# A change to a kernel

A Trainium2 kernel in raw Bass. Each change is traced through the code before it is run; then its result is given, and at the end why.

## The inputs

The reference program's inputs, by name, type and shape:

~~~text
x: float32 [3125, 96]
src: int32 [100000]
dst: int32 [100000]
edge_attr_16: float32 [100000, 16]
L0_gnn_bias1: float32 [96]
L0_gnn_bias2: float32 [96]
L0_gnn_gamma: float32 [96]
L0_gnn_beta: float32 [96]
L1_gnn_W_self1: float32 [96, 96]
L1_gnn_W_neigh1: float32 [96, 96]
L1_gnn_b1: float32 [96]
L1_gnn_W_self2: float32 [96, 96]
L1_gnn_W_neigh2: float32 [96, 96]
L1_gnn_b2: float32 [96]
L2_gnn_W1: float32 [96, 96]
L2_gnn_att_src1: float32 [96]
L2_gnn_att_dst1: float32 [96]
L2_gnn_b1: float32 [96]
L2_gnn_W2: float32 [96, 96]
L2_gnn_att_src2: float32 [96]
L2_gnn_att_dst2: float32 [96]
L2_gnn_b2: float32 [96]
L2_gnn_gn_weight: float32 [96]
L2_gnn_gn_bias: float32 [96]
L2_gnn_gn_mean_scale: float32 [96]
~~~

## The kernel

This version passes the check below. Parts that the changes do not touch are left out, as marked.

~~~python
from collections import namedtuple
from contextlib import ExitStack, contextmanager
import concourse.bass as bass
from concourse import mybir
F32, F16 = mybir.dt.float32, mybir.dt.float16
I32 = mybir.dt.int32
ALU = mybir.AluOpType
ACT = mybir.ActivationFunctionType
AX = mybir.AxisListType.X
P = 128
N = 3125
E = 100000
C = 96
# ... lines 14 to 16 left out
G = 5
NG = NT // G
# ... lines 19 to 23 left out
WT = 5
# ... lines 25 to 37 left out
QUAD = 4
# ... lines 39 to 69 left out
def semaphores(nc, k, phase, names):
    held = namedtuple(phase, names)(*[nc.alloc_semaphore(f"{phase}_{n}") for n in names.split()])
    k.held.extend(held)
    return held
# ... lines 74 to 87 left out
def load_windows(nc, k, d, eng, engine, load, keys, windows, landed):
    for at in range(0, len(windows), QUAD):
        some = windows[at:at + QUAD]
        _, starts = nc.values_load_multi_w_load_instructions(
# ... lines 92 to 96 left out
def build_adjacency(nc, k, d, c):
    def sb(name, shape, dt):
        return c.enter_context(nc.sbuf_tensor(name, shape, dt))
# ... lines 100 to 145 left out
    block = c.enter_context(nc.Block())
# ... lines 147 to 163 left out
    def _(sp):
        for part, array in zip((dst[0:EVEN, :], dst[EVEN:EP, :]), pieces(d.dst)):
            sp.dma_start(part, array).then_inc(dst_in, 16)
        sp.wait_ge(pads_ready, 3)
        sp.dma_start(d.keys[:, 0:LEAD], pads[:, :, 0:LEAD]).then_inc(keys_out, 16)
        sp.dma_start(d.keys[:, LEAD + E:KEYS], pads[:, :, LEAD:LEAD + WE]).then_inc(keys_out, 16)
        sp.wait_ge(codes_ready, 1)
        for part, array in zip((code_f[0:EVEN, :], code_f[EVEN:EP, :]), pieces(d.keys[1, LEAD:LEAD + E])):
            sp.dma_start(array, part).then_inc(keys_out, 16)
        sp.wait_ge(keys_out, key_writes)
        sp.wait_ge(starts_ready, 1)
        for load in range(len(LOADS)):
            if load >= 2:
                sp.wait_ge(keys_turned, load - 1)
            windows = range(FIRST[load], FIRST[load + 1])
            load_windows(nc, k, d, sp, mybir.EngineType.SP, load, window_keys,
                         windows[:len(windows) // 2] if load < 2 else windows, window_in[load])
        sp.wait_ge(x_in, 32)
        sp.wait_ge(flag_ready, 1)
        again = sp.value_load(missed, min_val=0, max_val=1)
        with sp.If(again):
            sp.dma_start(g_row_f, d.keys[0, LEAD:LEAD + E].rearrange("(p f) -> p f", p=EP)).then_inc(g_keys_in, 16)
            sp.dma_start(g_code, d.keys[1, LEAD:LEAD + E].rearrange("(p f) -> p f", p=EP)).then_inc(g_keys_in, 16)
            sp.wait_ge(g_keys_in, 32)
    @block.gpsimd
    def _(pool):
        chain = Chain(pool, pool_chain)
        pool.iota(bound[:, :], pattern=[[1, NW]], base=0, channel_multiplier=0,
                  allow_small_or_imprecise_dtypes=True).then_inc(iotas, 1)
        chain(pool.memset(k.ident[:, :], 0.0))
        pool.affine_select(out=k.ident[:, :], in_=k.ident[:, :], compare_op=ALU.not_equal, fill=1.0,
                           base=0, pattern=[[-1, P]], channel_multiplier=1).then_inc(idents, 1)
        pool.iota(own[:, :], pattern=[[CODES // 2 * QUAD, MOST // QUAD], [0, WT], [CODES // 2, QUAD]], base=0,
                  channel_multiplier=0, allow_small_or_imprecise_dtypes=True).then_inc(iotas, 1)
        pool.iota(rows_iota[:, :], pattern=[[1, P]], base=0, channel_multiplier=0,
                  allow_small_or_imprecise_dtypes=True).then_inc(iotas, 1)
        chain(pool.iota(codes_iota[:, :], pattern=[[1, CODES + 2]], base=0, channel_multiplier=0,
                        allow_small_or_imprecise_dtypes=True))
        pool.tensor_scalar(codes_iota[:, :], codes_iota[:, :], HALF, None, ALU.mult).then_inc(iotas, 1)
        pool.wait_ge(idents, 1)
        pool.tensor_copy(k.ident_h[:, :], k.ident[:, :]).then_inc(idents, 1)
        pool.tensor_scalar(k.loops_h[:, :], k.ident[:, :], UNIT, None, ALU.mult)
        pool.memset(zeros[:, :], 0.0).then_inc(idents, 1)
    @block.vector
    def _(dve):
        chain = Chain(dve, dve_chain)
# ... lines 210 to 248 left out
        def hot(load, q):
            h, first = q % 2, (q - quads(load)[0]) * QUAD * WT
# ... lines 251 to 308 left out
    def _(pe):
# ... lines 310 to 317 left out
        def turn(load):
# ... lines 319 to 323 left out
            for b in range(WT):
                last = nc.tensor.transpose(out[:, :, b, :], window_keys[0:rows, load % 2, b * P:(b + 1) * P], k.ident[0:rows, 0:rows])
# ... lines 326 to 385 left out
    def _(act):
        for part, array in zip((src[0:EVEN, :], src[EVEN:EP, :]), pieces(d.src)):
            act.dma_start(part, array).then_inc(src_in, 16)
        act.preload_act_table(ACT.Copy)
        act.wait_ge(dst_in, 32)
        nc.scalar.activation(dst_scaled, dst, ACT.Copy, scale=HALF * NT).then_inc(scaled_ready, 1)
        act.wait_ge(rows_ready, 1)
        nc.scalar.activation(row_f, row_i, ACT.Copy).then_inc(rows_f_ready, 1)
# ... lines 394 to 420 left out
        chain = Chain(act, act_chain)
        of = [load for load in range(len(LOADS)) for q in quads(load)]
# ... lines 423 to 425 left out
        for p in range(PAIRS):
# ... lines 427 to 431 left out
            nc.scalar.activation(k.ADJ[:, :, 2 * p * W:2 * (p + 1) * W].rearrange("p t (b o) -> p t b o", o=W),
                                 counts_of(2 * (p % HELD), 2), ACT.Copy, scale=UNIT).then_inc(stored, 1)
# ... lines 434 to 436 left out
            if 0 <= t < NT:
                chain(nc.scalar.activation(centred, k.X[:, t, :], ACT.Copy, scale=1.0 / C, accum_out=k.mean0[:, t:t + 1]))
# ... lines 439 to 445 left out
        with act.If(again):
            act.sem_inc(g_stored, 1)
            with act.Fori(0, NW) as w:
                act.wait_ge(g_window_done, w + 1)
                nc.scalar.activation(k.ADJ[:, :, bass.ds(w * W, W)].unsqueeze(2),
                                     counts_of(0, 1), ACT.Copy, scale=UNIT).then_inc(g_stored, 1)
# ... lines 452 to 461 left out
def tiles(ap, g, n=G):
    return ap[:, g * n:(g + 1) * n, :] if isinstance(g, int) else ap[:, bass.ds(g * n, n), :]
def group(ap, g):
    return ap[:, g * G:(g + 1) * G]
# ... lines 466 to 469 left out
def part(k, q, g):
    return tiles(k.Y, g)[:, :, q * C:(q + 1) * C]
def pe_aggregate(k, nc, pe, s, y_ready, reads, cols, after):
    def product(j, i):
        return nc.tensor.matmul(k.ps[:, j % G, 0:cols], k.ADJ[:, i, j * P:(j + 1) * P], k.Y[:, i, 0:cols],
                                start=i == 0, stop=i == NT - 1)
    for g in range(NG):
        pe.wait_ge(y_ready, g + 1)
        for j in range(G):
            for i in range(g * G, (g + 1) * G):
                last = product(j, i)
            if g == NG - 1:
                last.then_inc(s.summed, 1)
    for j in range(NT):
        if j >= G:
            pe.wait_ge(s.emptied, (j + 1 - G) * reads)
            for i in range(NT):
                last = product(j, i)
# ... lines 488 to 491 left out
def unscaled(nc, k, factor, g):
    return nc.vector.scalar_tensor_tensor(out=tiles(k.H, g), in0=tiles(k.H, g), scalar=1 / (SCALE * UNIT), in1=across(group(factor, g)),
                                          op0=ALU.mult, op1=ALU.mult)
def act_high(nc, k, g, high):
    nc.scalar.activation(part(k, 0, g), tiles(k.H, g), ACT.Copy, scale=SCALE).then_inc(high, 1)
def dve_low(nc, k, dve, g, high, y_ready):
    dve.wait_ge(high, g + 1)
    nc.vector.scalar_tensor_tensor(out=part(k, 1, g), in0=tiles(k.H, g), scalar=SCALE, in1=part(k, 0, g), op0=ALU.mult,
                                   op1=ALU.subtract).then_inc(y_ready, 1)
def dve_centre(nc, k, dve, chain, g, centred):
    mean = group(k.s1, g)
    chain(dve.tensor_reduce(mean, tiles(k.X, g), axis=AX, op=ALU.add))
    chain(dve.tensor_scalar(mean, mean, 1.0 / C, None, ALU.mult))
    dve.tensor_tensor(tiles(k.H, g), tiles(k.X, g), across(mean), ALU.subtract).then_inc(centred, 1)
def act_square(nc, k, act, g, centred, squared, read):
# ... lines 507 to 509 left out
    nc.scalar.activation(k.T2[:, g % 2, :, :], tiles(k.H, g), ACT.Square).then_inc(squared, 1)
def dve_square_sum(k, dve, g, squared, read):
    dve.wait_ge(squared, g + 1)
    dve.tensor_reduce(group(k.s2, g), k.T2[:, g % 2, :, :], axis=AX, op=ALU.add).then_inc(read, 1)
def dve_normalise(nc, k, dve, chain, read, variance, deviation, done, factor=None, high=None, y_ready=None):
# ... lines 515 to 520 left out
    for g in range(NG):
        nc.vector.scalar_tensor_tensor(out=tiles(k.H, g), in0=tiles(k.H, g), scalar=0.0, in1=across(group(k.s2, g)),
# ... lines 523 to 536 left out
def load_rows(sp, loads, done):
    for to, of in loads:
# ... lines 539 to 541 left out
def convolutions(nc, k, d, c, block):
    s = semaphores(nc, k, "c1", "chain vectors centred clipped root value high "
                   "y_ready summed emptied in_clipped in_root h_ready sums_ready centred_h squared_h squares_ready "
                   "var_h dev_h scaled affine gated")
    u = semaphores(nc, k, "c2", "value high y_ready summed emptied centred squared read variance deviation normal next_high next_y")
# ... lines 547 to 550 left out
    def _(sp):
        load_rows(sp, [(bias, d.bias1), (gamma, d.gamma), (beta, d.beta), (bias2, d.bias2)], s.vectors)
        sp.wait_ge(s.vectors, 4 * 16)
    @block.vector
    def _(dve):
        chain = Chain(dve, s.chain)
        chain(dve.tensor_scalar(k.clipped[:, 0, :], k.out_deg[:, :], 1.0, None, ALU.max))
        dve.tensor_tensor(k.clipped[:, 1, :], k.clipped[:, 0, :], k.var0[:, :], ALU.mult).then_inc(s.clipped, 1)
        for g in range(NG):
            dve.tensor_tensor(tiles(k.H, g), tiles(k.X, g), across(group(k.mean0, g)), ALU.subtract).then_inc(s.centred, 1)
# ... lines 561 to 564 left out
        for g in range(NG):
            nc.vector.scalar_tensor_tensor(out=tiles(k.H, g), in0=tiles(k.H, g), scalar=0.0,
                                           in1=across(group(k.roots[:, 1, :], g)),
# ... lines 568 to 571 left out
        chain(nc.vector.scalar_tensor_tensor(out=k.dis[:, :], in0=k.out_deg[:, :], scalar=1.0, in1=k.out_norm,
                                             op0=ALU.min, op1=ALU.mult))
        def degrees(g):
            dve.wait_ge(s.emptied, 2 * G * (g + 1))
            chain(dve.tensor_scalar(group(k.in_deg, g), group(k.in_deg, g), 1.0, None, ALU.max))
            dve.reciprocal(group(k.inv_deg, g), group(k.in_deg, g)).then_inc(s.in_clipped, 1)
        def finish(g):
            dve.wait_ge(s.in_root, g + 1)
            chain(dve.reciprocal(group(k.in_norm, g), group(k.in_norm, g)))
            chain(unscaled(nc, k, k.in_norm, g))
            dve.tensor_tensor(tiles(k.H, g), tiles(k.H, g), down(bias[:, :], G), ALU.add).then_inc(s.h_ready, 1)
        dve.wait_ge(s.vectors, 4 * 16)
        for j in range(NT):
            dve.wait_ge(s.summed, j + 1)
            add_parts(nc, k, tiles(k.H, j, 1), j % G).then_inc(s.emptied, 1)
# ... lines 587 to 594 left out
        for g in range(NG):
            dve.tensor_tensor(tiles(k.H, g), tiles(k.H, g), down(mean[:, :], G), ALU.subtract).then_inc(s.centred_h, 1)
# ... lines 597 to 601 left out
        def scaled(g):
            dve.tensor_tensor(tiles(k.H, g), tiles(k.H, g), down(scale[:, :], G), ALU.mult).then_inc(s.scaled, 1)
        scaled(0)
        for g in range(NG):
# ... lines 606 to 608 left out
            dve.tensor_tensor(tiles(k.H, g), tiles(k.H, g), down(beta[:, :], G), ALU.add).then_inc(s.affine, 1)
# ... lines 610 to 612 left out
        def residual(g):
            dve.wait_ge(u.emptied, G * (g + 1))
            chain(unscaled(nc, k, k.in_norm, g))
            chain(dve.tensor_tensor(tiles(k.X, g), tiles(k.X, g), tiles(k.H, g), ALU.add))
# ... lines 617 to 619 left out
        for j in range(NT):
            dve.wait_ge(u.summed, j + 1)
            add_parts(nc, k, tiles(k.H, j, 1), j % G).then_inc(u.emptied, 1)
# ... lines 623 to 627 left out
    def _(pool):
        for g in range(NG):
            pool.wait_ge(s.gated, g + 1)
            pool.tensor_tensor(tiles(k.H, g), tiles(k.H, g), across(group(k.out_norm, g)), ALU.mult).then_inc(u.value, 1)
    @block.scalar
    def _(act):
        act.wait_ge(s.clipped, 1)
        nc.scalar.activation(k.roots[:, :, :], k.clipped[:, :, :], ACT.Sqrt).then_inc(s.root, 1)
        for g in range(NG):
            act.wait_ge(s.value, g + 1)
            act_high(nc, k, g, s.high)
        for g in range(NG):
            act.wait_ge(s.in_clipped, g + 1)
            nc.scalar.activation(group(k.in_norm, g), group(k.in_deg, g), ACT.Sqrt).then_inc(s.in_root, 1)
        for g in range(NG):
            act.wait_ge(s.centred_h, g + 1)
            nc.scalar.activation(tiles(k.T, g), tiles(k.H, g), ACT.Square).then_inc(s.squared_h, 1)
        act.wait_ge(s.var_h, 1)
        nc.scalar.activation(shift[:, :], scale[:, :], ACT.Sqrt).then_inc(s.dev_h, 1)
        for g in range(NG):
            act.wait_ge(s.affine, g + 1)
            nc.scalar.activation(tiles(k.H, g), tiles(k.H, g), ACT.Sigmoid).then_inc(s.gated, 1)
        for g in range(NG):
            act.wait_ge(u.value, g + 1)
            act_high(nc, k, g, u.high)
        for g in range(NG):
            act_square(nc, k, act, g, u.centred, u.squared, u.read)
        act_deviation(nc, k, act, u.variance, u.deviation)
        for g in range(NG):
            act.wait_ge(u.normal, g + 1)
            act_high(nc, k, g, u.next_high)
    @block.tensor
    def _(pe):
        def column_sums(j):
            if j % G == G - 2 and j > G:
                pe_column_sums(nc, k, pe, s.h_ready, k.H, sums, j // G - 1)
        pe_aggregate(k, nc, pe, s, s.y_ready, 2, ONE + 1, column_sums)
        pe_column_sums(nc, k, pe, s.h_ready, k.H, sums, NG - 1).then_inc(s.sums_ready, 1)
        for g in range(NG):
            last = pe_column_sums(nc, k, pe, s.squared_h, k.T, squares, g)
        last.then_inc(s.squares_ready, 1)
        pe_aggregate(k, nc, pe, u, u.y_ready, 1, ONE, lambda j: None)
def sage(nc, k, d, c, block):
    names = "high summed emptied scaled_a agg_ready turned copied product added "
    s = semaphores(nc, k, "sg1", names + "chain inputs parts_ready total_ready bound bound_root weights relu")
    u = semaphores(nc, k, "sg2", names + "y_ready biased centred squared read variance deviation normal stored x_stored")
# ... lines 674 to 682 left out
    k.residual_stored, k.x_stored, k.h_ready = u.stored, u.x_stored, u.normal
    TURNED, PRODUCT = 5, 6
    @block.sync
    def _(sp):
        sp.dma_start(w1[:, 0:C], d.W_neigh1).then_inc(s.inputs, 16)
        sp.dma_start(w1[:, C:2 * C], d.W_self1).then_inc(s.inputs, 16)
        sp.dma_start(b1_column[:, :], d.b1.rearrange("(f a) -> f a", a=1)).then_inc(s.inputs, 16)
        load_rows(sp, [(b1, d.b1), (b2, d.b2)], s.inputs)
        sp.dma_start(w2[:, 0:C], d.W_neigh2).then_inc(s.inputs, 16)
        sp.dma_start(w2[:, C:2 * C], d.W_self2).then_inc(s.inputs, 16)
        sp.wait_ge(u.added, NT)
        sp.dma_start(d.kept_x, k.X).then_inc(u.x_stored, 16)
        for g in range(NG):
            sp.wait_ge(u.normal, g + 1)
            sp.dma_start(tiles(d.residual, g), tiles(k.H, g)).then_inc(u.stored, 16)
        sp.wait_ge(s.inputs, 7 * 16)
    @block.vector
    def _(dve):
        chain = Chain(dve, s.chain)
# ... lines 702 to 712 left out
        dve.tensor_scalar(w1[:, :], w1[:, :], size[0:C, 2:3], None, ALU.mult).then_inc(s.weights, 1)
        dve.tensor_scalar(w2[:, :], w2[:, :], size[0:C, 1:2], None, ALU.mult).then_inc(s.weights, 1)
        def mean_of(j, v):
            out = A[:, j % 3, :]
            dve.wait_ge(v.summed, j + 1)
            if j >= 3:
                dve.wait_ge(v.turned, j - 2)
# ... lines 720 to 722 left out
        def output_1(j):
            dve.wait_ge(s.product, j + 1)
# ... lines 725 to 734 left out
        def output_2(j):
            dve.wait_ge(u.product, j + 1)
# ... lines 737 to 751 left out
    def _(act):
        act.wait_ge(s.bound, 1)
        nc.scalar.activation(size[:, 1:2], size[:, 0:1], ACT.Sqrt).then_inc(s.bound_root, 1)
        def copy_turned(j, v):
            act.wait_ge(v.turned, j + 1)
            if j >= 2:
                act.wait_ge(v.product, j - 1)
            nc.scalar.activation(HT[:, j % 2, :], k.ps[0:C, TURNED, 0:2 * P], ACT.Copy).then_inc(v.copied, 1)
        def relu(g):
            act.wait_ge(s.added, G * (g + 1))
            nc.scalar.activation(tiles(k.H, g), tiles(k.H, g), ACT.Relu).then_inc(s.relu, 1)
# ... lines 763 to 778 left out
    def _(pe):
        def turn(j, v):
            pe.wait_ge(v.agg_ready, j + 1)
            if j >= 1:
                pe.wait_ge(v.copied, j)
            nc.tensor.transpose(k.ps[0:C, TURNED, 0:P], A[:, j % 3, :], k.ident[:, :])
            nc.tensor.transpose(k.ps[0:C, TURNED, P:2 * P], k.H[:, j, :], k.ident[:, :]).then_inc(v.turned, 1)
        def multiply(j, v, w):
            pe.wait_ge(v.copied, j + 1)
            if j >= 2:
                pe.wait_ge(v.added, j - 1)
            bank = k.ps[:, PRODUCT + j % 2, 0:C]
            nc.tensor.matmul(bank, HT[:, j % 2, 0:P], w[:, 0:C], start=True, stop=False)
            nc.tensor.matmul(bank, HT[:, j % 2, P:2 * P], w[:, C:2 * C], start=False, stop=True).then_inc(v.product, 1)
        def step(v, w):
            def after(j):
                if j == 0 and v is s:
                    pe.wait_ge(s.parts_ready, 1)
                    nc.tensor.matmul(k.ps[:, PRODUCT, 0:1], k.ones[0:C, :], parts[:, 0:1], start=True,
                                     stop=True).then_inc(s.total_ready, 1)
                if 1 <= j <= NT:
# ... lines 800 to 805 stand in the diff
        for v, y_ready, w in ((s, k.y_ready, w1), (u, u.y_ready, w2)):
            after = step(v, w)
# ... lines 808 to 822 stand in the diff
    scratch = [a.rearrange("p (t f) -> p t f", f=BC) for a in scratch]
    HT = k.spare[0:C, 0:2 * G * P].rearrange("p (a q) -> p a q", a=2)
# ... lines 825 to 841 stand in the diff
        for ch in range(2):
            load_destinations(k, d, sp, ch, k.row_ready[ch])
        if first:
            sp.wait_ge(k.residual_stored, NG * 16)
    @block.vector
    def _(dve):
# ... lines 848 to 858 stand in the diff
            for a in range(2):
                if g:
                    dve.wait_ge(s.low_ready, 2 * (g - 1) + a + 1)
                dve.tensor_tensor(scratch[a], tiles(k.Hg, g)[:, :, 0:BC], group(factors[a], g).unsqueeze(2).to_broadcast([P, G, BC]),
                                  ALU.mult).then_inc(s.t_ready, 1)
        def low(g):
            for a in range(2):
                dve.wait_ge(s.high_ready, 2 * g + a + 1)
                into = tiles(features[a], g)
                nc.vector.scalar_tensor_tensor(out=into[:, :, BC:2 * BC], in0=scratch[a], scalar=FEATURE_SCALE, in1=into[:, :, 0:BC],
                                               op0=ALU.mult, op1=ALU.subtract).then_inc(s.low_ready, 1)
        chain(dve.memset(k.Hg[:, :, C:C + 1], 1.0))
        if first:
            adj = flat(k.ADJ[:, :, :])
            most = adj[:, 0:(NT - 1) * (NP + P)].rearrange("p (t q) -> p t q", q=NP + P)[:, :, 0:P]
# ... lines 874 to 882 stand in the diff
                low(g - 2)
            if g >= 1:
                scaled(g - 1)
                largest(dve, g - 1)
        dve.wait_ge(s.emptied_d, NG)
        chain.later(dve.tensor_scalar(k.s3[:, :], k.a_s[:, :], -1.0, None, ALU.mult))
        chain(dve.tensor_scalar(k.s2[:, :], k.a_d[:, :], -1.0, None, ALU.mult))
        chain.later(dve.tensor_tensor(k.s2[:, :], k.s2[:, :], k.a_d[:, :], ALU.max))
        chain.later(dve.tensor_reduce(ext[:, 0:1], k.a_s[:, :], axis=AX, op=ALU.max))
# ... lines 892 to 899 left out
        chain.later(dve.tensor_scalar(k.a_s5[:, :], k.a_s[:, :], STEEP, None, ALU.mult))
        dve.wait_ge(s.ex_turned, 1)
        chain(dve.tensor_reduce(ext[0:4, 4:5], k.ps[0:4, 6, 0:P], axis=AX, op=ALU.max))
        dve.tensor_scalar(ext[0:4, 5:9], k.ident[0:4, 0:4], ext[0:4, 4:5], None, ALU.mult).then_inc(s.ex_diag, 1)
        low(NG - 1)
        dve.wait_ge(s.ex_rows, 1)
        chain.later(dve.tensor_copy(ext[:, 16:18], k.ps[:, 7, 0:2]))
        chain.later(dve.tensor_scalar(ext[0:1, 9:10], k.ps[0:1, 7, 3:4], SMALL / LARGEST * SMALLEST, BIG, ALU.is_lt, ALU.mult))
        chain(dve.tensor_reduce(ext[0:1, 0:1], k.ps[0:1, 7, 0:4], axis=AX, op=ALU.max))
        chain(dve.tensor_scalar(k.wide[0:1, 0:1], ext[0:1, 0:1], ext[0:1, 9:10], SMALL, ALU.max, ALU.is_gt))
    @block.scalar
    def _(act):
        act.preload_act_table(ACT.Exp)
        def factor(g):
# ... lines 914 to 919 stand in the diff
            for a in range(2):
                act.wait_ge(s.t_ready, 2 * g + a + 1)
                nc.scalar.activation(tiles(features[a], g)[:, :, 0:BC], scratch[a], ACT.Copy, scale=FEATURE_SCALE).then_inc(s.high_ready, 1)
        for g in range(NG):
            act.wait_ge(s.turned, g + 1)
            if g >= 2:
                act.wait_ge(s.product, g - 1)
# ... lines 927 to 935 stand in the diff
        high(NG - 2)
# ... lines 937 to 946 stand in the diff
                pe.wait_ge(s.copied, g - 1)
            for t in range(G):
                last = nc.tensor.transpose(turned_banks(g)[:, t * P:(t + 1) * P], k.H[:, g * G + t, :], k.ident[:, :])
# ... lines 950 to 962 stand in the diff
                turn(g)
            if g >= 1:
                multiply(g - 1)
        pe.wait_ge(s.emptied_d, NG)
        nc.tensor.transpose(k.ps[0:NT, 2, 0:P], k.a_d[:, :], k.ident[:, :]).then_inc(s.ad_turned, 1)
        pe.wait_ge(s.extremes, 1)
        nc.tensor.transpose(k.ps[0:4, 6, 0:P], ext[:, 0:4], k.ident[:, :]).then_inc(s.ex_turned, 1)
        pe.wait_ge(s.ex_diag, 1)
        nc.tensor.matmul(k.ps[:, 7, 0:4], k.ones[0:4, :], ext[0:4, 5:9], start=True, stop=True).then_inc(s.ex_rows, 1)
# ... lines 972 to 985 left out
def attend(nc, k, d, name, b):
    with ExitStack() as c:
        t = semaphores(nc, k, name, "chain step_ready over_ready under_ready used bank_done first_out both_out z_ready sum_ready "
                       "h_written row_0 row_1 vectors")
        exact_names = "chain max_ready max_turned uv_ready diag_ready rows_ready exp_ready prob_ready used out_copied out_turned small h_written"
        s = namedtuple(name + "_exact", exact_names)(*t[0:len(exact_names.split())])
        own = c.enter_context(nc.sbuf_tensor(f"{name}_masks", [P, OWN * 320], F32))
# ... lines 993 to 995 left out
        vectors = c.enter_context(nc.sbuf_tensor(f"{name}_vectors", [P, 3 * CHUNK + G], F32))
        peak, u, v = (vectors[:, n * CHUNK:(n + 1) * CHUNK] for n in range(3))
        rz = vectors[:, 3 * CHUNK:]
        block = c.enter_context(nc.Block())
# ... lines 1000 to 1004 left out
        def exact_vector(dve):
# ... lines 1006 to 1017 left out
            def shifts(ch, n):
                dve.wait_ge(s.max_turned, ch + 1)
                ad, pk, uu, vv = k.a_d[:, nodes(ch, n)], peak[:, 0:n], u[:, 0:n], v[:, 0:n]
# ... lines 1021 to 1027 left out
            def larger(ch, i, n):
                e = i % len(EXPS)
                dve.wait_ge(s.exp_ready, ch * NT + (i + 1))
                bank = k.ps[:, EXPS[e], 0:n * P]
                dve.tensor_tensor(bank, bank, exp_v[:, e, 0:n * P], ALU.max).then_inc(s.small, 1)
            def probabilities(ch, first, n):
                larger(ch, 0, n)
                for i in range(NT):
# ... lines 1036 to 1038 left out
                    if not first or i >= 2:
# ... lines 1040 to 1050 left out
            chain(dve.memset(k.Hg[:, :, C:C + 1], 1.0))
            chain(dve.tensor_scalar(k.a_s5[:, :], k.a_s[:, :], SLOPE, None, ALU.mult))
# ... lines 1053 to 1058 left out
            chain(dve.tensor_scalar(k.a_unit[:, :], k.a_s[:, :], ext[:, 17:18], ext[:, 5:6], ALU.add, ALU.mult))
# ... lines 1060 to 1080 left out
        def exact_gpsimd(pool):
            for row_in in k.row_ready:
                pool.wait_ge(row_in, 16)
            def diagonals(ch, n):
                pool.wait_ge(s.uv_ready, ch + 1)
                for a, of in ((0, u), (1, v)):
                    pool.tensor_tensor(diag[:, a, 0:n * P].rearrange("p (b q) -> p b q", q=P),
                                       k.ident[:, :].unsqueeze(1).to_broadcast([P, n, P]),
# ... lines 1089 to 1092 left out
        def exact_scalar(act):
            def exponentials(ch, first, n):
                act.wait_ge(s.rows_ready, ch + 1)
                for i in range(NT):
# ... lines 1097 to 1099 left out
                    elif not first:
                        act.wait_ge(s.prob_ready, ch * NT)
                    nc.scalar.activation(k.ps[:, EXPS[e], 0:n * P], k.ps[:, ROWS_U, 0:n * P], ACT.Exp, bias=k.a_s[:, i:i + 1])
                    nc.scalar.activation(exp_v[:, e, 0:n * P], k.ps[:, ROWS_V, 0:n * P], ACT.Exp,
                                         bias=k.a_s5[:, i:i + 1]).then_inc(s.exp_ready, 1)
                act.wait_ge(s.used, (ch + 1) * NT)
                nc.scalar.activation(out_sb[0:C + 1, 0:n * P], k.ps[0:C + 1, OUT, 0:n * P], ACT.Copy).then_inc(s.out_copied, 1)
# ... lines 1107 to 1110 left out
        def exact_tensor(pe):
            def turn_maxima(ch, first, n):
                pe.wait_ge(s.max_ready, ch + 1)
                if not first:
                    pe.wait_ge(s.h_written, ch - 1)
                for b in range(n):
                    last = nc.tensor.transpose(k.ps[:, TURN, b * P:(b + 1) * P], odd[:, b * P:(b + 1) * P], k.ident[:, :])
                last.then_inc(s.max_turned, 1)
            def rows(ch, first, n):
                pe.wait_ge(s.diag_ready, ch * 2 + 2)
                if not first:
                    pe.wait_ge(s.exp_ready, ch * NT)
# ... lines 1123 to 1125 left out
            def turn_output(ch, n):
                pe.wait_ge(s.out_copied, ch + 1)
                for b in range(n):
                    last = nc.tensor.transpose(k.ps[:, TURN, b * (C + 1):(b + 1) * (C + 1)],
                                               out_sb[0:C + 1, b * P:(b + 1) * P], k.ident[0:C + 1, 0:C + 1])
                last.then_inc(s.out_turned, 1)
            def products(ch, n):
                for i in range(NT):
                    pe.wait_ge(s.prob_ready, ch * NT + (i + 1))
                    nc.tensor.matmul(k.ps[0:C + 1, OUT, 0:n * P], k.Hg[:, i, 0:C + 1], prob[:, i % 2, 0:n * P],
                                     start=i == 0, stop=i == NT - 1).then_inc(s.used, 1)
            turn_maxima(0, True, CHUNK)
            rows(0, True, CHUNK)
            products(0, CHUNK)
# ... lines 1140 to 1142 left out
            products(1, CHUNK)
            with pe.Fori(0, NC - 2) as r:
# ... lines 1145 to 1147 left out
                products(r + 2, CHUNK)
# ... lines 1149 to 1151 left out
            products(NC, REST)
# ... lines 1153 to 1157 left out
        dead, free_h = flat(k.Hg), flat(k.H[:, :, :])
# ... lines 1159 to 1191 left out
        def small_vector(dve):
# ... lines 1193 to 1204 left out
            def write(ch):
                out = tiles(k.H, ch)
# ... lines 1207 to 1232 left out
        def small_scalar(act):
# ... lines 1234 to 1240 left out
            def first_out(ch, q):
# ... lines 1242 to 1248 left out
                nc.scalar.activation(parts[:, q, :], bank_of(j)[:, 0:2 * BC], ACT.Copy, scale=k.in_norm[:, j:j + 1]).then_inc(t.first_out, 1)
# ... lines 1250 to 1257 left out
        def small_tensor(pe):
            def product(ch, i, q):
# ... lines 1260 to 1265 left out
            def use(ch, i, blocks):
# ... lines 1267 to 1269 left out
                for q in blocks:
# ... lines 1271 to 1273 left out
                    end = product(ch, i, q)
# ... lines 1275 to 1290 left out
        def _(sp):
            wide = sp.value_load(k.wide[0:1, 0:1], min_val=0, max_val=1)
            with sp.If(wide):
                pass
            with sp.Else():
                small_sync(sp)
            load_rows(sp, [(k.mscale, d.gn_mean_scale), (k.gat_bias, b)], t.vectors)
            sp.wait_ge(t.vectors, 2 * 16)
        @block.vector
        def _(dve):
            wide = dve.value_load(k.wide[0:1, 0:1], min_val=0, max_val=1)
            with dve.If(wide):
                exact_vector(dve)
            with dve.Else():
                small_vector(dve)
        @block.gpsimd
        def _(pool):
            wide = pool.value_load(k.wide[0:1, 0:1], min_val=0, max_val=1)
            with pool.If(wide):
                exact_gpsimd(pool)
        @block.scalar
        def _(act):
            wide = act.value_load(k.wide[0:1, 0:1], min_val=0, max_val=1)
            with act.If(wide):
                exact_scalar(act)
            with act.Else():
                small_scalar(act)
        @block.tensor
        def _(pe):
            wide = pe.value_load(k.wide[0:1, 0:1], min_val=0, max_val=1)
            with pe.If(wide):
                exact_tensor(pe)
            with pe.Else():
                small_tensor(pe)
            sums = k.ps[:, 5, 0:C]
            for i in range((NG - 1) * G):
                nc.tensor.matmul(sums, k.ones[:, :], k.H[:, i, :], start=i == 0, stop=False)
BATCH = 5
NBATCH = NT // BATCH
# ... lines 1330 to 1343 left out
def graph_norm(nc, k, d, c, block, name, last):
    s = semaphores(nc, k, name, "chain vectors sums_ready centred_h squared_h squares_ready var_h dev_h "
                   "first second third fourth fifth centred squared read variance deviation normal high y_ready loops_gone back x_back shifted early_turned early_a early_v")
    beta, scale, dev = (c.enter_context(nc.sbuf_tensor(f"{name}_{n}", [P, C], F32)) for n in "beta scale dev".split())
# ... lines 1348 to 1350 left out
    k.h_ready, k.y_ready = s.third, s.y_ready
    k.early_a, k.early_v = s.early_a, s.early_v
    def early_copy(eng, q):
        eng.wait_ge(s.early_turned, q + 1)
        if EARLY_BY[q] == "a":
            nc.scalar.activation(batch_of(k, *EARLY_TURNS[q]), turn_bank(k, q), ACT.Copy).then_inc(s.early_a, 1)
        else:
            nc.vector.tensor_copy(batch_of(k, *EARLY_TURNS[q]), turn_bank(k, q)).then_inc(s.early_v, 1)
    def early_copies(eng, first, end):
        who = "a" if eng is nc.scalar else "v"
        for q in range(first, end):
            if EARLY_BY[q] == who:
                early_copy(eng, q)
    def early_turns(pe, first, end):
        for q in range(first, end):
# ... lines 1366 to 1374 left out
    def _(sp):
        load_rows(sp, [(weight, d.gn_weight), (beta, d.gn_bias)], s.vectors)
        if last:
            sp.dma_start(R[:, :, :], d.residual).then_inc(s.back, 16)
            sp.dma_start(k.X, d.kept_x).then_inc(s.x_back, 16)
            sp.wait_ge(s.back, 16)
            sp.wait_ge(s.x_back, 16)
        sp.wait_ge(s.vectors, 2 * 16)
    @block.gpsimd
    def _(pool):
        if not last:
            pool.wait_ge(s.vectors, 2 * 16)
            for g in range(NG):
                pool.wait_ge(s.first, g + 1)
                pool.tensor_tensor(tiles(k.H, g), tiles(k.H, g), down(beta[:, :], G), ALU.add).then_inc(s.second, 1)
        else:
            adj = flat(k.ADJ[:, :, :])
            most = adj[:, 0:(NT - 1) * (NP + P)].rearrange("p (t q) -> p t q", q=NP + P)[:, :, 0:P]
            pool.tensor_tensor(most, most, k.loops_h[:, :].unsqueeze(1).to_broadcast([P, NT - 1, P]),
                               ALU.subtract).then_inc(s.loops_gone, 1)
            end = adj[:, (NT - 1) * (NP + P):NT * NP]
            pool.tensor_tensor(end, end, k.loops_h[:, :], ALU.subtract).then_inc(s.loops_gone, 1)
            pool.wait_ge(s.back, 16)
            pool.wait_ge(s.vectors, 2 * 16)
            pool.tensor_tensor(R[:, :, :], R[:, :, :], down(beta[:, :]), ALU.add).then_inc(s.shifted, 1)
            pool.wait_ge(s.x_back, 16)
            for g in range(NG):
                pool.wait_ge(s.third, g + 1)
                pool.tensor_tensor(tiles(k.X, g), tiles(k.X, g), tiles(k.H, g), ALU.add).then_inc(s.fourth, 1)
    @block.vector
    def _(dve):
        chain = Chain(dve, s.chain)
        if last:
            early_copies(dve, 0, EARLY_1)
        chain(nc.vector.scalar_tensor_tensor(out=shift[:, :], in0=k.mscale, scalar=-1.0, in1=k.gat_bias, op0=ALU.add, op1=ALU.mult))
        dve.wait_ge(s.sums_ready, 1)
        chain(nc.vector.scalar_tensor_tensor(out=mean[:, :], in0=sums, scalar=1.0 / N, in1=k.mscale, op0=ALU.mult, op1=ALU.mult))
        chain(dve.tensor_tensor(mean[:, :], mean[:, :], shift[:, :], ALU.add))
        for g in range(NG):
            dve.tensor_tensor(tiles(k.H, g), tiles(k.H, g), down(mean[:, :], G), ALU.subtract).then_inc(s.centred_h, 1)
# ... lines 1415 to 1422 left out
        def step(n, g):
            H = tiles(k.H, g)
            if n == 0:
                dve.tensor_tensor(H, H, down(scale[:, :], G), ALU.mult).then_inc(s.first, 1)
            elif n == 1 and last:
                dve.wait_ge(s.first, g + 1)
                dve.tensor_tensor(H, H, tiles(R, g), ALU.add).then_inc(s.second, 1)
# ... lines 1430 to 1432 left out
            elif n == 4:
                dve.wait_ge(s.fourth, g + 1)
                dve.tensor_reduce(group(k.s1, g), tiles(k.X, g), axis=AX, op=ALU.add).then_inc(s.fifth, 1)
# ... lines 1436 to 1440 left out
        if last:
            dve.wait_ge(s.fifth, NG)
            chain(dve.tensor_scalar(k.s1[:, :], k.s1[:, :], 1.0 / C, None, ALU.mult))
            for g in range(NG):
                dve.tensor_tensor(tiles(k.H, g), tiles(k.X, g), across(group(k.s1, g)), ALU.subtract).then_inc(s.centred, 1)
# ... lines 1446 to 1450 left out
    def _(act):
        if last:
            early_copies(act, 0, EARLY_1)
        for g in range(NG):
            act.wait_ge(s.centred_h, g + 1)
            nc.scalar.activation(tiles(k.T, g), tiles(k.H, g), ACT.Square).then_inc(s.squared_h, 1)
        if last:
            early_copies(act, EARLY_1, EARLY_2)
        act.wait_ge(s.var_h, 1)
        nc.scalar.activation(dev[:, :], scale[:, :], ACT.Sqrt).then_inc(s.dev_h, 1)
        if last:
            early_copies(act, EARLY_2, EARLY_3)
            for g in range(NG):
                act_square(nc, k, act, g, s.centred, s.squared, s.read)
                early_copies(act, EARLY_3 + 2 * g, EARLY_3 + 2 * (g + 1))
            act_deviation(nc, k, act, s.variance, s.deviation)
            for g in range(NG):
                act.wait_ge(s.normal, g + 1)
                act_high(nc, k, g, s.high)
                early_copies(act, EARLY_3 + 10 + 2 * g, min(EARLY_3 + 10 + 2 * (g + 1), EARLY_4))
    @block.tensor
    def _(pe):
        for i in range((NG - 1) * G, NT - 1):
            nc.tensor.matmul(sums, k.ones[:, :], k.H[:, i, :], start=False, stop=False)
        nc.tensor.matmul(sums, k.ones[0:LAST, :], k.H[0:LAST, NT - 1, :], start=False, stop=True).then_inc(s.sums_ready, 1)
        if last:
            early_turns(pe, 0, EARLY_2)
        for g in range(NG):
            last_sum = pe_column_sums(nc, k, pe, s.squared_h, k.T, squares, g)
        last_sum.then_inc(s.squares_ready, 1)
        if last:
            early_turns(pe, EARLY_2, EARLY_4)
def sum_over_sources(nc, k, d, c, block):
    s = semaphores(nc, k, "l3", "chain turned copied_v copied_a used emptied final stored")
    back = flat(k.R[:, :, :])[:, 0:NBATCH * BATCH * P // 2].bitcast(F16).rearrange("p (m q) -> p m q", m=NBATCH)
    rest = [(j, m) for j in range(NT) for m in range(NBATCH) if (j, m) not in EARLY_TURNS]
    place = {b: r for r, b in enumerate(rest)}
    def copied(eng, r):
        eng.wait_ge(s.copied_v if r % 2 else s.copied_a, r // 2 + 1)
    def may_copy(eng, r):
        eng.wait_ge(s.turned, r + 1)
# ... lines 1492 to 1494 left out
    def _(dve):
        chain = Chain(dve, s.chain)
        def copies(j):
            for r, b in enumerate(rest):
                if b[0] == j and r % 2:
                    may_copy(dve, r)
                    dve.tensor_copy(back[:, r % NBATCH, :], turn_bank(k, r)).then_inc(s.copied_v, 1)
        def collect(j):
            dve.wait_ge(s.used, place[j, NBATCH - 1] + 1)
            add_parts(nc, k, tiles(k.H, j, 1), 5 + j % 3).then_inc(s.emptied, 1)
            if j % G == G - 1:
                g = j // G
                dve.wait_ge(s.emptied, j + 1)
                chain(unscaled(nc, k, k.dis, g))
                dve.tensor_tensor(tiles(k.X, g), tiles(k.X, g), tiles(k.H, g), ALU.add).then_inc(s.final, 1)
        copies(0)
        for j in range(NT):
            if j + 1 < NT:
                copies(j + 1)
            collect(j)
    @block.scalar
    def _(act):
        for r in range(0, len(rest), 2):
            may_copy(act, r)
            nc.scalar.activation(back[:, r % NBATCH, :], turn_bank(k, r), ACT.Copy).then_inc(s.copied_a, 1)
    @block.tensor
    def _(pe):
        def turn(r):
            if r >= NBATCH:
                copied(pe, r - NBATCH)
# ... lines 1525 to 1527 left out
            last.then_inc(s.turned, 1)
        def use(j, m):
            r = place.get((j, m))
            if r is not None:
                copied(pe, r)
# ... lines 1533 to 1536 left out
            turned = batch_of(k, j, m) if r is None else back[:, r % NBATCH, :]
            for i in range(BATCH):
                last = nc.tensor.matmul(k.ps[:, 5 + j % 3, 0:ONE], turned[:, i * P:(i + 1) * P], k.Y[:, m * BATCH + i, 0:ONE],
# ... lines 1540 to 1553 left out
    def _(sp):
        for g in range(NG):
            sp.wait_ge(s.final, g + 1)
            if g < NG - 1:
                sp.dma_start(d.out[g * G * P:(g + 1) * G * P, :].rearrange("(t p) f -> p t f", p=P),
                             tiles(k.X, g)).then_inc(s.stored, 16)
        sp.dma_start(d.out[(NG - 1) * G * P:(NT - 1) * P, :].rearrange("(t p) f -> p t f", p=P),
                     k.X[:, (NG - 1) * G:NT - 1, :]).then_inc(s.stored, 16)
        sp.dma_start(d.out[(NT - 1) * P:N, :], k.X[0:LAST, NT - 1, :]).then_inc(s.stored, 16)
        sp.wait_ge(s.stored, (NG + 1) * 16)
class OnChip:
    pass
def network(nc, d):
    with ExitStack() as c:
        def sb(name, shape, dt):
            return c.enter_context(nc.sbuf_tensor(name, shape, dt))
        k = OnChip()
        k.held = []
        k.ADJ = sb("adjacency", [P, NT, NP], F16)
        x_memory = sb("x_sb", [P, NT * BC], F32)
        k.X = x_memory[:, 0:NT * C].rearrange("p (t f) -> p t f", f=C)
        k.G1 = x_memory[:, :].bitcast(F16).rearrange("p (t f) -> p t f", f=2 * BC)
        k.ident, k.ident_h, k.loops_h = sb("ident", [P, P], F32), sb("ident_h", [P, P], F16), sb("loops_h", [P, P], F16)
        k.ones, k.ones_h = sb("ones", [P, P], F32), sb("ones_h", [P, 2], F16)
        k.out_deg, k.mean0, k.var0 = (sb(n, [P, NT], F32) for n in ("out_deg", "mean0", "var0"))
        with ExitStack() as c2:
            build_adjacency(nc, k, d, c2)
        k.H = sb("h_sb", [P, NT, C], F32)
        k.loose = sb("loose", [P, NT * BC], F32)
# ... lines 1583 to 1585 left out
        y32 = sb("y_sb", [P, NT * (C + 2) + 2 * G * P + 2 * C], F32)[:, :]
        k.Y = y32[:, 0:NT * YC // 2].bitcast(F16).rearrange("p (t f) -> p t f", f=YC)
        k.T = y32[:, 0:NT * C].rearrange("p (t f) -> p t f", f=C)
        k.Hg = y32[:, 0:NT * (C + 2)].rearrange("p (t f) -> p t f", f=C + 2)
        k.spare = y32[:, NT * (C + 2):]
        k.T2 = y32[:, NT * YC // 2:NT * YC // 2 + 2 * G * C].rearrange("p (a t f) -> p a t f", a=2, f=C)
        k.clipped, k.roots = sb("clipped", [P, 2, NT], F32), sb("roots", [P, 2, NT], F32)
        k.out_norm = k.roots[:, 0, :]
        scalars = sb("node_scalars", [P, 11, NT], F32)
        k.s1, k.s2, k.s3, k.in_norm, k.in_deg, k.inv_deg, k.dis, k.a_s, k.a_s5, k.a_unit, k.a_d = (
            scalars[:, n, :] for n in range(11))
        k.mscale, k.gat_bias = (k.spare[:, 2 * G * P + n * C:2 * G * P + (n + 1) * C] for n in range(2))
# ... lines 1598 to 1613 stand in the diff
            sum_over_sources(nc, k, d, c, block)
INPUTS = {
    "x": "x", "src": "src", "dst": "dst",
    "L0_gnn_bias1": "bias1", "L0_gnn_bias2": "bias2", "L0_gnn_gamma": "gamma", "L0_gnn_beta": "beta",
    "L1_gnn_W_self1": "W_self1", "L1_gnn_W_neigh1": "W_neigh1", "L1_gnn_b1": "b1",
    "L1_gnn_W_self2": "W_self2", "L1_gnn_W_neigh2": "W_neigh2", "L1_gnn_b2": "b2",
    "L2_gnn_W1": "W1", "L2_gnn_att_src1": "att_src1", "L2_gnn_att_dst1": "att_dst1", "L2_gnn_b1": "gat_b1",
    "L2_gnn_W2": "W2", "L2_gnn_att_src2": "att_src2", "L2_gnn_att_dst2": "att_dst2", "L2_gnn_b2": "gat_b2",
    "L2_gnn_gn_weight": "gn_weight", "L2_gnn_gn_bias": "gn_bias", "L2_gnn_gn_mean_scale": "gn_mean_scale",
}
def program(nc, shapes):
    arrays = {short: nc.dram_tensor(f"in_{name}", shapes[name][0], shapes[name][1], kind="ExternalInput").ap()
              for name, short in INPUTS.items()}
    arrays["keys"] = nc.dram_tensor("edge_keys", [2, KEYS], F32).ap()
    arrays["residual"] = nc.dram_tensor("residual", [P, NT, C], F32).ap()
    arrays["a_dst"] = nc.dram_tensor("a_dst_rows", [NT, P], F32).ap()
    arrays["kept_x"] = nc.dram_tensor("kept_x", [P, NT, C], F32).ap()
    arrays["out"] = nc.dram_tensor("out_x", [N, C], F32, kind="ExternalOutput").ap()
# ... lines 1632 to 1642 left out
~~~

## The check

Each version is built for the chip and then run in the instruction-level simulator with its race detector on. The run must end, and the outputs must be finite and agree with the reference within bounds. A version can fail by a data race, a semaphore race, a deadlock, NaN or inf, wrong values, a read of memory that it has not written, or a refusal by the build. The simulator fills memory that was never written with NaN and refuses most reads of bytes that still belong to an earlier tile.

## Change 1, to the kernel above

~~~diff
--- before.py
+++ after.py
@@ -800,6 +800,7 @@
                     turn(j - 1, v)
                 if j == 2 and v is s:
                     pe.wait_ge(s.weights, 2)
+                    pe.wait_ge(k.weights_copied, 4)
                 if j >= 2:
                     multiply(j - 2, v, w)
             return after
@@ -808,15 +809,41 @@
             pe_aggregate(k, nc, pe, v, y_ready, 1, ONE, after)
             after(NT)
             after(NT + 1)
+def attention_weights(nc, k, d, c, block):
+    s = semaphores(nc, k, "weights", "loads turned copied")
+    w_in = c.enter_context(nc.sbuf_tensor("weights_w", [C, 2, C], F32))
+    a_in = c.enter_context(nc.sbuf_tensor("weights_a", [C, 2, 2], F32))
+    layers = ((d.W1, d.att_src1, d.att_dst1), (d.W2, d.att_src2, d.att_dst2))
+    turned, logits = k.ps[0:C, 7, 0:2 * C], k.ps[0:C, 7, 2 * C:2 * C + 4]
+    k.weights_copied = s.copied
+    k.att_weights = c.enter_context(nc.sbuf_tensor("att_weights", [C, C + 2], F32))[:, :], k.att_weights_2
+    @block.sync
+    def _(sp):
+        for n, (w, *a) in enumerate(layers):
+            sp.dma_start(w_in[:, n, :], w).then_inc(s.loads, 16)
+            for e in range(2):
+                sp.dma_start(a_in[:, n, e:e + 1], a[e].rearrange("(f a) -> f a", a=1)).then_inc(s.loads, 16)
+        sp.wait_ge(s.loads, 6 * 16)
+    @block.tensor
+    def _(pe):
+        pe.wait_ge(s.loads, 6 * 16)
+        for n in range(2):
+            nc.tensor.transpose(turned[:, n * C:(n + 1) * C], w_in[:, n, :], k.ident[0:C, 0:C]).then_inc(s.turned, 1)
+            nc.tensor.matmul(logits[:, 2 * n:2 * n + 2], w_in[:, n, :], a_in[:, n, :], start=True, stop=True).then_inc(s.turned, 1)
+    @block.vector
+    def _(dve):
+        dve.wait_ge(s.turned, 4)
+        for n in range(2):
+            dve.tensor_copy(k.att_weights[n][:, 0:C], turned[:, n * C:(n + 1) * C]).then_inc(s.copied, 1)
+            dve.tensor_copy(k.att_weights[n][:, C:C + 2], logits[:, 2 * n:2 * n + 2]).then_inc(s.copied, 1)
 def load_destinations(k, d, sp, ch, done):
     sp.dma_start(k.spare[:, ch % 2 * G * P:(ch % 2 + 1) * G * P].rearrange("p (t q) -> p t q", q=P),
                  d.a_dst[ch * G:(ch + 1) * G, :].unsqueeze(0).to_broadcast([P, G, P])).then_inc(done, 16)
-def prepare_attention(nc, k, d, c, block, name, w, a_src, a_dst, first):
-    s = semaphores(nc, k, name, "chain loads w_turned w_copied turned copied product emptied_d exp_ready t_ready high_ready low_ready "
+def prepare_attention(nc, k, d, c, block, name, layer):
+    first = layer == 0
+    s = semaphores(nc, k, name, "chain turned copied product emptied_d emptied_a exp_ready t_ready high_ready low_ready "
                    "sized ad_turned ad_copied ad_stored row_0 row_1 extremes ex_turned ex_diag ex_rows")
-    w_in = c.enter_context(nc.sbuf_tensor(f"{name}_w", [C, C], F32))
-    a_in = c.enter_context(nc.sbuf_tensor(f"{name}_a", [C, 2], F32))
-    weights = c.enter_context(nc.sbuf_tensor(f"{name}_weights", [C, C + 2], F32))
+    weights = k.att_weights[layer]
     ext = k.ext
     size = c.enter_context(nc.sbuf_tensor(f"{name}_size", [P, NG], F32))
     scratch = [c.enter_context(nc.sbuf_tensor(f"{name}_scaled", [P, G * BC], F32))[:, :], flat(k.H[:, :, :])[:, 0:G * BC]]
@@ -825,17 +852,15 @@
     factors, features = (k.s1, k.a_unit), (k.G1, k.G2)
     k.row_ready = s.row_0, s.row_1
     def largest(dve, g):
-        dve.wait_ge(s.emptied_d, g + 1)
+        dve.wait_ge(s.emptied_a, g + 1)
         dve.tensor_reduce(size[:, g:g + 1], tiles(k.Hg, g)[:, :, 0:C], axis=mybir.AxisListType.XY, op=ALU.max,
                           apply_absolute_value=True).then_inc(s.sized, 1)
     def turned_banks(g):
         return flat(k.ps[0:C, g % 2 * 2:g % 2 * 2 + 2, :])[:, 0:G * P]
+    def products(g):
+        return k.ps[:, 4 + g % 2, 0:G * (C + 2)].rearrange("p (t f) -> p t f", f=C + 2)
     @block.sync
     def _(sp):
-        sp.dma_start(w_in[:, :], w).then_inc(s.loads, 16)
-        sp.dma_start(a_in[:, 0:1], a_src.rearrange("(f a) -> f a", a=1)).then_inc(s.loads, 16)
-        sp.dma_start(a_in[:, 1:2], a_dst.rearrange("(f a) -> f a", a=1)).then_inc(s.loads, 16)
-        sp.wait_ge(s.loads, 48)
         sp.wait_ge(s.ad_copied, 1)
         sp.dma_start(d.a_dst, HT[0:NT, 0, 0:P]).then_inc(s.ad_stored, 16)
         sp.wait_ge(s.ad_stored, 16)
@@ -848,11 +873,10 @@
         chain = Chain(dve, s.chain)
         def evict(g):
             dve.wait_ge(s.product, g + 1)
-            products = k.ps[:, 4 + g % 2, 0:G * (C + 2)].rearrange("p (t f) -> p t f", f=C + 2)
-            dve.tensor_copy(group(k.a_s, g), products[:, :, C])
-            dve.tensor_copy(group(k.a_d, g), products[:, :, C + 1])
-            dve.tensor_copy(tiles(k.Hg, g)[:, :, 0:C], products[:, :, 0:C]).then_inc(s.emptied_d, 1)
+            dve.tensor_copy(group(k.a_d, g), products(g)[:, :, C + 1])
+            dve.tensor_copy(group(k.a_s, g), products(g)[:, :, C]).then_inc(s.emptied_d, 1)
         def scaled(g):
+            dve.wait_ge(s.emptied_a, g + 1)
             dve.wait_ge(s.exp_ready, 2 * (g + 1))
             if g == 0:
                 dve.wait_ge(s.turned, 2)
@@ -874,9 +898,6 @@
             chain.later(dve.tensor_tensor(most, most, k.loops_h[:, :].unsqueeze(1).to_broadcast([P, NT - 1, P]), ALU.add))
             end = adj[:, (NT - 1) * (NP + P):NT * NP]
             chain.later(dve.tensor_tensor(end, end, k.loops_h[:, :], ALU.add))
-        dve.wait_ge(s.w_turned, 2)
-        dve.tensor_copy(weights[:, 0:C], k.ps[0:C, 6, 0:C]).then_inc(s.w_copied, 1)
-        dve.tensor_copy(weights[:, C:C + 2], k.ps[0:C, 7, 0:2]).then_inc(s.w_copied, 1)
         for g in range(NG):
             evict(g)
             if g >= 2:
@@ -914,6 +935,9 @@
             act.wait_ge(s.emptied_d, g + 1)
             for a, scale in ((0, 1.0), (1, SLOPE)):
                 nc.scalar.activation(group(factors[a], g), group(k.a_s, g), ACT.Exp, scale=scale).then_inc(s.exp_ready, 1)
+        def empty(g):
+            act.wait_ge(s.product, g + 1)
+            nc.scalar.activation(tiles(k.Hg, g)[:, :, 0:C], products(g)[:, :, 0:C], ACT.Copy).then_inc(s.emptied_a, 1)
         def high(g):
             if g == 0 and first:
                 act.wait_ge(k.x_stored, 16)
@@ -927,9 +951,11 @@
             nc.scalar.activation(HT[:, g % 2, :], turned_banks(g), ACT.Copy).then_inc(s.copied, 1)
             if g >= 1:
                 factor(g - 1)
+                empty(g - 1)
             if g >= 2:
                 high(g - 2)
         factor(NG - 1)
+        empty(NG - 1)
         act.wait_ge(s.ad_turned, 1)
         nc.scalar.activation(HT[0:NT, 0, 0:P], k.ps[0:NT, 2, 0:P], ACT.Copy).then_inc(s.ad_copied, 1)
         nc.scalar.activation(k.in_norm[:, :], k.a_d[:, :], ACT.Exp, scale=1 - SLOPE).then_inc(s.exp_ready, 1)
@@ -937,10 +963,6 @@
         high(NG - 1)
     @block.tensor
     def _(pe):
-        pe.wait_ge(s.loads, 48)
-        pe.wait_ge(k.h_ready, 1)
-        nc.tensor.transpose(k.ps[0:C, 6, 0:C], w_in[:, :], k.ident[0:C, 0:C]).then_inc(s.w_turned, 1)
-        nc.tensor.matmul(k.ps[0:C, 7, 0:2], w_in[:, :], a_in[:, :], start=True, stop=True).then_inc(s.w_turned, 1)
         def turn(g):
             pe.wait_ge(k.h_ready, g + 1)
             if g >= 2:
@@ -950,13 +972,12 @@
             last.then_inc(s.turned, 1)
         def multiply(g):
             pe.wait_ge(s.copied, g + 1)
-            if g == 0:
-                pe.wait_ge(s.w_copied, 2)
             if g >= 2:
                 pe.wait_ge(s.emptied_d, g - 1)
+                pe.wait_ge(s.emptied_a, g - 1)
             for t in range(G):
                 last = nc.tensor.matmul(k.ps[:, 4 + g % 2, t * (C + 2):(t + 1) * (C + 2)], HT[:, g % 2, t * P:(t + 1) * P],
-                                        weights[:, :], start=True, stop=True)
+                                        weights, start=True, stop=True)
             last.then_inc(s.product, 1)
         for g in range(NG + 1):
             if g < NG:
@@ -1598,16 +1619,18 @@
         k.unscale = sb("unscale", [P, 2], F32)
         k.ext = sb("extremes", [P, 18], F32)
         k.wide = sb("wide", [1, 1], I32)
+        k.att_weights_2 = sb("att_weights_2", [C, C + 2], F32)[:, :]
         k.ps = c.enter_context(nc.psum_tensor("banks", [P, 8, 512], F32))
         with phases(nc) as (c, block):
             convolutions(nc, k, d, c, block)
+            attention_weights(nc, k, d, c, block)
             sage(nc, k, d, c, block)
-            prepare_attention(nc, k, d, c, block, "prep1", d.W1, d.att_src1, d.att_dst1, True)
+            prepare_attention(nc, k, d, c, block, "prep1", 0)
         attend(nc, k, d, "gat1", d.gat_b1)
         clear_semaphores(nc, k)
         with phases(nc) as (c, block):
             graph_norm(nc, k, d, c, block, "norm1", False)
-            prepare_attention(nc, k, d, c, block, "prep2", d.W2, d.att_src2, d.att_dst2, False)
+            prepare_attention(nc, k, d, c, block, "prep2", 1)
         attend(nc, k, d, "gat2", d.gat_b2)
         with phases(nc) as (c, block):
             graph_norm(nc, k, d, c, block, "norm2", True)
~~~

### Trace

1. The hunks in order.
 - PE in `sage`: `pe.wait_ge(k.weights_copied, 4)` at j == 2 of the first step.
 - New `attention_weights`: SBUF `w_in` [96,2,96], `a_in` [96,2,2] and `att_weights` [96,98]; PSUM bank 7, columns 0..195; semaphores loads, turned, copied.
 - `prepare_attention`: signature changed, three semaphores dropped, `emptied_a` added, its own weight buffers dropped.
 - `largest` waits on `emptied_a`; `products(g)` names bank 4 + g%2.
 - SP loads removed. `evict` keeps only the a_d and a_s copies, and `scaled` gains a wait.
 - DVE weight copies from banks 6 and 7 removed.
 - ACT gains `empty(g)`, called after each `factor(g)`.
 - PE weight turn removed; `multiply` loses `w_copied` and gains `emptied_a`.
 - `network`: persistent `att_weights_2`, the new call and the new arguments.

2. Names and lifetimes. `k.att_weights_2` is assigned before the first `phases`. `attention_weights` runs before `sage`, so `k.weights_copied` exists when the sage PE body is traced. Layer 0's tile lives in the first phase's `c` and is used only by `prep1`. Layer 1's tile is persistent, so `prep2` reads allocated memory. Both are APs, so `k.att_weights[n][:, 0:C]` and the bare `weights` operand are legal. `for n, (w, *a)` gives `a` two vectors, and the calls pass layers 0 and 1.

3. Loads. Six DMAs add 16 each to `loads`, and both SP and PE wait for `6 * 16` = 96, the full sum. No partial count is used, so the Trainium skill's warning about several DMAs on one semaphore (DMA page) does not apply. Every element of `w_in` and `a_in` is written: n = 0,1 and e = 0,1. SP reaches these loads after `s.vectors` reaches 64, which depends on DMAs alone.

4. Products in bank 7. For n = 0 the transpose writes columns 0..95 and the matmul 192..193; for n = 1, columns 96..191 and 194..195. 196 fp32 columns fit one 512-column bank. Does `start=True` spoil the earlier results? The PSUM page of the Trainium skill says `first_mm` clears bits over the bank but not data, and nothing here accumulates across the instructions. The transposes are fp32. The results survive.

5. Does DVE read bank 7 while PE writes it? DVE waits `s.turned, 4`, met only at the fourth PE completion. PE then goes on to sage's aggregation in banks 0..4, then bank 6 for the total and bank 5 for the turns. Bank 7 returns at `multiply(1)` (PRODUCT + 1), called at j == 3. The new wait for 4 copies stands at j == 2, before it. Closed by `pe.wait_ge(k.weights_copied, 4)`.

6. Earlier use of bank 7 in `convolutions`: the banks of `sums` and `squares` are in lines left out. Whichever they are, DVE consumes them before it computes the affine step. The second `pe_aggregate` needs `u.y_ready`, which follows `affine`, `gated`, `u.value`, `u.high`. PE reaches the new transposes after that.

7. Deadlock across sections. DVE meets `s.turned, 4` after its whole convolutions body. PE needs `u.emptied` from that body to finish the aggregation, and `loads` from SP. ACT and DVE finish the normalisation between themselves. After the copies, DVE supplies `parts_ready` and `weights`. PE's wait at j == 2 comes after `parts_ready`, which DVE posts later than its copies. No cycle.

8. Are the weights seen by `prep1`'s PE? `multiply(0)` no longer waits for `w_copied`. PE passed `weights_copied >= 4` in sage, earlier on its own queue, and a queue's wait holds what follows. For `prep2` the phase boundaries and `attend` lie between, and DVE wrote `att_weights_2` in phase one. The two copies fill columns 0..95 and 96..97, so all 98 are written.

9. ACT and DVE on one product bank. Both read bank 4 + g%2, and the Trainium skill calls even read against read a collision (PSUM page). Can `empty(g)` overlap `evict(g)`? `product >= g + 1` alone would permit it. But ACT issues `factor(g)` first, whose `act.wait_ge(s.emptied_d, g + 1)` is met by the a_s copy, the second of DVE's two reads; a_d's is earlier on the strict FIFO. For g = 0, DVE reads bank 4, posts 1, ACT computes two exps, then reads bank 4. DVE may meanwhile run `evict(1)` on bank 5. `evict(2)` on bank 4 needs product 3, and `multiply(2)` waits `emptied_a >= 1`. The last, `factor(NG - 1)` then `empty(NG - 1)`, has the same order. Closed for every g.

10. PE against ACT. `multiply(g)` waits for both counts >= g - 1: g = 2 needs 1, g = 4 needs 3. That is exactly tile group g - 2 emptied from that bank.

11. `Hg`. ACT writes columns 0..95; DVE's memset writes column 96. The memset precedes `evict(0)`, whose `emptied_d` precedes `empty(0)`, so even the interleaved accesses are ordered. `scaled(g)` reads `Hg` after `dve.wait_ge(s.emptied_a, g + 1)`, and `largest` likewise. `Hg` shares bytes with Y and T, and its start with T2's end (2400..2450 words, if YC is 192). `empty(0)` follows product 1, copied 1, turned 1 and `h_ready` 1. In phase one that is `u.normal`, past the variance sums; in phase two it is `s.third`, past the squares. Old readers are done.

12. Removed ordering. The `w_copied` wait also told PE that DVE had entered this section. What now guards banks 4 and 5? `multiply(0)` requires `h_ready` 1. In phase one DVE has drained aggregation bank 4 by then, and ACT has copied turn bank 5 before starting its prep. In phase two `sums` in bank 5 is read before centring. Banks 6 and 7 are next written after `extremes` and `ex_diag`, both from DVE late in this section.

13. Loop by hand.
 - First trips: PE turn 0, then turn 1, multiply 0. ACT copies 0 and 1, then needs emptied_d 1 from `evict(0)`, and posts exp 2 and emptied_a 1. DVE `evict(1)` needs product 2, from PE turn 2 (copied 1) and multiply 1 (copied 2). `scaled(0)` then passes.
 - Middle: ACT trip 2 needs turned 3, product 1 and emptied_d 2, posts emptied_a 2, and `high(0)` needs t_ready 2 from `scaled(0)`. DVE `evict(2)` needs product 3, which needs copied 3 and emptied_a 1. `scaled(1)` needs emptied_a 2, already posted.
 - Last: multiply 4 needs copied 5 and counts 3. `evict(4)` posts 5, ACT passes `factor(4)` and `empty(4)`, and PE turns a_d after emptied_d 5. `empty(4)` waits on nothing later than `product` 5. No cycle.

14. Values. `evict` reads column C into a_s and C + 1 into a_d, as before. `empty` is an unscaled fp32 `ACT.Copy`, legal from PSUM to SBUF. Later DVE reads of a_s and a_d sit behind `dve.wait_ge(s.emptied_d, NG)`.

15. Space and semaphores. Phase one gains 768 + 16 + 392 + 392 - 784 = 784 bytes per partition; phase two loses 392; `attend` gains 392. The adjacency alone is 25 * 3200 * 2 = 160000 bytes and memory is tight, but some lines are left out, and the total is not formed here. Semaphores change by +3 - 3 + 1 = +1 in phase one and -2 in phase two.

16. No fault follows from the printed lines. The riskiest new access is ACT's read of the product bank beside DVE's, closed by `act.wait_ge(s.emptied_d, g + 1)` in the `factor(g)` issued just before `empty(g)`. What remains is the unseen space total. The forecast is a pass.

Verdict before the run: it passes the check (chance of passing: 84 in 100).

### Result

The version failed with a data race.

~~~text
RaceCondition: Single-core race (core 0)
WRITE(h_sb) without proper synchronization with prior op READ(h_sb) that updates sg2_stored to 16, but this WRITE only waited on sg2_stored >= 0. The prior op is SDMA packets on HWDGE queue of SP (qSPDynamicHW) engines 0,1,2,3,4,5,6,7,8,9,10,11,12,13,14,15 (#208 on engine 0).
Prior Instruction I-6852 :  SP DMACopy wait:S[sg2_normal]>=1 out=[dt.float32@residual_set:[[2400, 128], [1, 480]]] in=[dt.float32@h_sb_set:[[2400, 128], [1, 480]]] queue=qSPDynamicHW mode=Copy oob_is_err=True cce_op=AluOpType.bypass single_packet=False ant_dge_precooked=True  update:S[sg2_stored]+=16
Current Instruction I-9193 : DVE TensorTensor out=[dt.float32@h_sb_set:[[2400, 128], [1, 485]]] in=[dt.float32@y_sb_set:[[3922, 128], [98, 5], [1, 97]], dt.float32@node_scalars_set+225:[[275, 128], [1, 5], [0, 97]]] op=AluOpType.mult  update:S[prep1_t_ready]++1
~~~

## Trying a fix

The write is DVE's `scaled(0)` with a = 1: `scratch[1]` is the first G * BC = 485 words of `h_sb`, so it spans tile groups 0 and 1. The read is SP's first residual DMA, 480 words from offset 0, counted on `sg2_stored`. DVE waits only for PE's `s.turned`. Before the change, SP's weight loads followed the five residual DMAs on the same rings, and their full count of 48 released PE, then DVE through `w_turned`; a later packet's write follows an earlier packet's read. Removing those loads and waits dropped this order. SP's own wait comes too late. DVE needs `k.residual_stored` at its full `NG * 16`: a partial count does not name the finished DMAs. `high(0)` already waits for `x_stored`, so X is guarded.

~~~diff
--- before.py
+++ after.py
@@ -881,4 +881,6 @@
             if g == 0:
                 dve.wait_ge(s.turned, 2)
+                if first:
+                    dve.wait_ge(k.residual_stored, NG * 16)
             for a in range(2):
                 if g:
~~~

All five residual reads of H finish before DVE's first scratch write. The wait cannot close a cycle: DVE posts every `u.normal` before this section, and SP issues the five DMAs without needing anything from it. The second phase skips the wait, having no residual store. No memory or semaphore is added. The remaining risk is another order that the removed loads supplied to a left-out line, or a fault that this race hid. Chance of passing: 88 in 100.

The patched version passed the check.

The run confirms that the wait closes the reported race and that no second fault shows; the patched version was not run on a chip. The patch cures the fault. It holds back the write to `scratch[0]` too, though only a = 1 touches H, so a wait inside the loop would also serve. "DVE waits only for PE's `s.turned`" is false: `scaled(0)` also waits for `s.emptied_a` and `s.exp_ready`. That DVE posts every `u.normal` before this section rests on left-out lines.

## Why change 1 failed

Source bytes of an SP DMA may be overwritten by compute only behind a wait that proves the read finished; by the DMA page of the Trainium skill, the DMA's own full completion count proves it, and so does the completion of later descriptors in every ring that the DMA used. The old order was indirect: within one ring a later packet's write follows an earlier packet's read, and the stores and the prep loads each spread over 16 engines. PE's `s.loads, 48` and DVE's `s.w_turned, 2` carried that order to `scaled`. A chip has no order here either and could store overwritten values in `residual`; not run.

The trace in hindsight. Step 12 went wrong. Headed "Removed ordering", it took the lost waits only as a guard for "banks 4 and 5" and banks 6 and 7, as if PSUM were all they protected. Step 3 checked the moved loads for a full count, never for what their old position behind the residual stores had ordered. Step 11 tested `Hg`, but no step visited `scratch`, whose second entry is printed unchanged as a view of `k.H`. Listing H's readers would have shown `sp.dma_start(tiles(d.residual, g), tiles(k.H, g)).then_inc(u.stored, 16)`, and a search for `k.residual_stored` only SP's late wait. The `k.x_stored` wait in `high(0)` had no counterpart for H in `scaled` until the patched version. Step 16 therefore ranked the wrong access as riskiest, and its "No fault follows from the printed lines" is false: the store, the alias and the write are all printed. Step 11 also reversed an overlap: T2 starts at word `NT * YC // 2` and `Hg` ends at word 2450, so any shared words are at the end of `Hg` and the start of T2; this does not bear on the failure.

To carry over. When a change moves or removes a DMA together with the waits on it, list the earlier DMAs on the same rings whose reads those waits also proved finished, and check that every later overwrite of their source buffers, aliases included, is still ordered after those reads.
